# A change to a kernel

A Trainium2 kernel in raw Bass. Each change is traced through the code before it is run; then its result is given, and at the end why.

## The inputs

From the reference program:

~~~python
kernel_name = 'mk_xattn_seq_d1_seqx_r4_33b51e'
~~~

The reference program's inputs, by name, type and shape:

~~~text
x: float32 [8, 512, 512]
ctx_2048: float32 [8, 1601, 512]
L0_xattn_ln1_w: float32 [512]
L0_xattn_ln1_b: float32 [512]
L0_xattn_ln2_w: float32 [512]
L0_xattn_ln2_b: float32 [512]
L0_xattn_maa_x: float32 [512]
L0_xattn_maa_w: float32 [512]
L0_xattn_maa_k: float32 [512]
L0_xattn_maa_v: float32 [512]
L0_xattn_maa_r: float32 [512]
L0_xattn_maa_g: float32 [512]
L0_xattn_maa_w1: float32 [512, 160]
L0_xattn_maa_w2: float32 [5, 32, 512]
L0_xattn_time_decay: float32 [512]
L0_xattn_decay_w1: float32 [512, 64]
L0_xattn_decay_w2: float32 [64, 512]
L0_xattn_faaaa: float32 [32, 16, 1]
L0_xattn_Wr: float32 [512, 512]
L0_xattn_Wk: float32 [512, 512]
L0_xattn_Wv: float32 [512, 512]
L0_xattn_Wg: float32 [512, 512]
L0_xattn_Wo: float32 [512, 512]
L0_xattn_gn_w: float32 [512]
L0_xattn_gn_b: float32 [512]
L0_xattn_fmaa_k: float32 [512]
L0_xattn_fmaa_r: float32 [512]
L0_xattn_fWk: float32 [512, 512]
L0_xattn_fWr: float32 [512, 512]
L0_xattn_fWv: float32 [512, 512]
~~~

## The kernel

This version passes the check below. Parts that the changes do not touch are left out, as marked.

~~~python
from contextlib import ExitStack
import numpy as np
import concourse.bass as bass
from concourse import mybir
F32 = mybir.dt.float32
BF16 = mybir.dt.bfloat16
ALU = mybir.AluOpType
ACT = mybir.ActivationFunctionType
P = 128
BATCH, T, C = 8, 512, 512
HEAD = 16
EPS = 1e-5
G = C // P
TILES = T // P
HG = P // HEAD
J4 = 4
SLOTS = HEAD // 2
LORA = 32
DECAY = 64
KINDS = ("w", "k", "v", "r", "g")
VECS = ("ln1_w", "ln1_b", "ln2_w", "ln2_b", "maa_x", "maa_w", "maa_k", "maa_v", "maa_r", "maa_g",
        "time_decay", "faaaa", "gn_w", "gn_b", "fmaa_k", "fmaa_r")
BIG = ("Wv", "Wk", "Wr", "Wg", "Wo", "fWr", "fWk", "fWv")
SMALL = ("vecs", "lora1", "lora2", "dec1", "second", "ident", "sel_v", "sel_r", "ones",
         "avg", "center", "states", "s0")
MIX_ORDER = ("w", "v", "k", "r", "g")
MULS = len(KINDS) * G
STACK = 3 * J4 * 16
ACT_JOBS = 5 * G + 2 * G + 2 + 2 + TILES + G
DVE_JOBS = MULS + 2 * TILES
PROJECTIONS = {
    0: [(0, 1, "v")], 1: [(0, 1, "k")], 2: [(0, 1, "w")], 3: [(0, 1, "r")], 7: [(0, 0, "g"), (0, 1, "g")],
    8: [(0, 2, "v")], 9: [(0, 2, "k")], 10: [(0, 2, "w"), (0, 2, "r"), (0, 2, "g")],
    16: [(0, 3, "v")], 18: [(0, 3, "r")], 19: [(0, 3, "k")], 20: [(0, 3, "w")],
    25: [(1, 0, "v")], 26: [(1, 0, "k")], 27: [(0, 3, "g"), (1, 0, "w")], 29: [(1, 0, "r")],
}
MIX_AT = {4: "g", 22: "w", 23: "v", 24: "k", 25: "r"}
OUT_AT = {5: (0, 1), 6: (2, 3)}
RECEPTANCE_AT = {11: (0, 1), 12: (2, 3)}
KEY_AT = {13: (0, 1), 14: (2, 3)}
VALUE_AT = {15: (0, 1), 16: (2,), 17: (3,)}
TOTAL_AT = {16: (0, 1), 17: (2, 3)}
LN2_NORM, LN2_TRANSPOSE, KEY_MIX, RECEPTANCE_MIX = 7, 8, 9, 10
LN1_STATS, LN1_NORM, LN1_TRANSPOSE, LOW_RANK_IN, LOW_RANK, DECAY_SLOT = 16, 17, 18, 19, 21, 24
FINISH = {"centre": 1, "variance": 2, "rs": 2, "normalise": 3, "affine": 4, "gated": 4,
          "diagonal": 5, "head_sums": 6, "diagonal_v": 7}
REDUCE_FIRST = ()
STATE_BUF = [i % 3 for i in range(SLOTS)]
STATE_AGO = [2, 2, 5] + [3] * (SLOTS - 3)
def projections(b, slot, more):
    return [(b + ahead, g, kind) for ahead, g, kind in PROJECTIONS.get(slot, ()) if more or not ahead]
class Banks:
    def __init__(self, banks, jobs_per_row):
        self.banks, self.jobs, self.n, self.loop = banks, jobs_per_row, 0, 0
        self.read = [None, None]
    def take(self, read_sem=None, value=None, per_row=None):
        at = self.n % 2
        self.n += 1
        free, self.read[at] = self.read[at], (read_sem, value, per_row)
        return self.banks[at], self.loop + self.n, free
    def enter(self, b):
        self.first, self.loop, self.kept = self.n, (b - 1) * self.jobs, list(self.read)
        if self.read[0]:
            self.read = [(sem, value + (b - 1) * per, per) if per is not None else None for sem, value, per in self.read]
    def leave(self):
        assert self.n - self.first == self.jobs and self.jobs % 2 == 0
        rows = BATCH - 2
        self.n, self.loop = self.first + rows * self.jobs, 0
        if self.kept[0] and self.kept[0][2] is not None:
            assert all(a[0] is k[0] for a, k in zip(self.read, self.kept))
            self.read = [(sem, value + rows * per, per) for sem, value, per in self.kept]
def wait(eng, sem, value):
    if isinstance(value, int) and value <= 0:
        return
    eng.wait_ge(sem, value)
def rows_done(b, ahead):
    return min(b + ahead + 1, BATCH) if isinstance(b, int) else b + ahead + 1
def build(nc, dram, out):
    with ExitStack() as ctx:
        def sb(name, shape, dt=F32):
            return ctx.enter_context(nc.sbuf_tensor(name, shape, dt))
        def psum(name):
            return ctx.enter_context(nc.psum_tensor(name, [P, T], F32))
        def sem(name):
            return ctx.enter_context(nc.semaphore(name))
        W = {n: sb(f"W_{n}", [P, G, C]) for n in BIG}
        small = {n: sb(f"c_{n}", dram[n].shape, dram[n].dtype) for n in SMALL}
        vecs = small["vecs"]
        eps, half = sb("eps", [P, 1]), sb("half", [P, 1])
        wait_carrier = sb("wait_carrier", [P, 1])
        half_gn = sb("half_gn", [P, 2, G])
        def vec(name, c):
            return vecs[:, VECS.index(name), c:c + 1]
        bufA = sb("bufA", [P, TILES, C])
        bufB = sb("bufB", [P, G, T + 1])
        bufD = sb("bufD", [P, G, T])
        x1 = sb("x1", [P, TILES, C])
        mixed = {k: sb(f"mixed_{k}", [P, G, T]) for k in "kvrg"}
        mixed["w"] = bufA
        xxx = bufA
        t4 = sb("t4", [P, T])
        tanhs = sb("tanhs", [DECAY + LORA, T])
        td, tg = tanhs[0:DECAY, :], tanhs[DECAY:DECAY + LORA, :]
        stats, mv, sd = ({n: sb(f"{name}{n}", shape) for n in (1, 2)} for name, shape in
                         (("stats", [P, TILES, 6]), ("mv", [P, TILES, 2]), ("sd", [P, TILES])))
        pk, pr, pv, pw = (sb(n, [P, 2, T]) for n in ("pk", "pr", "pv", "pw"))
        gate = sb("gate", [P, G, T])
        v_hi, v_mid, v_lo = (sb(n, [P, T], BF16) for n in ("v_hi", "v_mid", "v_lo"))
        v_stack = sb("v_stack", [3 * 32, 2, J4, T], BF16)
        state = sb("state", [P, 3, 2, T + 1])
        diag = sb("diag", [P, T])
        fin_y = sb("fin_y", [P, T])
        fin_s = sb("fin_s", [P, T])
        yg = sb("yg", [P, G, T])
        ps_bc = [psum("ps_bc0"), psum("ps_bc1")]
        ps_y, ps_f = psum("ps_y"), psum("ps_f")
        ps_a = [psum("ps_a0"), psum("ps_a1")]
        ps_d = [psum("ps_d0"), psum("ps_d1")]
        big_in = {n: sem(f"{n}_in") for n in BIG}
        small_in, x_in, res_in, out_stored = sem("small_in"), sem("x_in"), sem("res_in"), sem("out_stored")
        stack_in = [sem("stack_in0"), sem("stack_in1")]
        consts_set = sem("consts_set")
        a_full, d_full = sem("a_full"), sem("d_full")
        bc_full, kv_set, s0_set, scan_set, rs_set, red_done = map(
            sem, ("bc_full", "kv_set", "s0_set", "scan_set", "rs_set", "red_done"))
        k_set, r_set, v_set, e_set, w_set, th_set, gate_set = map(
            sem, ("k_set", "r_set", "v_set", "e_set", "w_set", "th_set", "gate_set"))
        vhi_set, vrest_set, vmid_set, vlo_set = map(sem, ("vhi_set", "vrest_set", "vmid_set", "vlo_set"))
        diag_set, diag_full, dv_set, y_set, cen_full, yc_set, sq_set, var_full = map(
            sem, ("diag_set", "diag_full", "dv_set", "y_set", "cen_full", "yc_set", "sq_set", "var_full"))
        gsd_set, grs_set, yn_set, z_set, yg_set = map(sem, ("gsd_set", "grs_set", "yn_set", "z_set", "yg_set"))
        ln_stats, ln_aggr, ln_sd, ln_rs, ln_norm, ln_out, ln_edge = (
            {n: sem(f"ln{n}_{name}") for n in (1, 2)}
            for name in ("stats", "aggr", "sd", "rs", "norm", "out", "edge"))
        sx_set, xxx_set, t_set, mul_set, mix_set, td_set = map(
            sem, ("sx_set", "xxx_set", "t_set", "mul_set", "mix_set", "td_set"))
        x1_set, sxc_set, xk_set, xr_set, rth_set, rr_set, relu_set, kk_set, rk_set, sum_set = map(
            sem, ("x1_set", "sxc_set", "xk_set", "xr_set", "rth_set", "rr_set", "relu_set", "kk_set", "rk_set",
                  "sum_set"))
        gate_bank = {}
        x_rows = dram["x"].rearrange("b (n p) c -> b p n c", p=P)
        out_rows = out.rearrange("b (n p) c -> b p n c", p=P)
        def stack_loaded(b, g):
            return STACK * (2 * b + g // 2 + 1)
        block = ctx.enter_context(nc.Block())
        @block.sync
        def _(sp):
            def load_x(b):
                if isinstance(b, int) and b < 2:
                    wait(sp, td_set, 2 * b)
                else:
                    wait(sp, relu_set, G * (b - 1))
                sp.dma_start(bufA[:, :, :], x_rows[b]).then_inc(x_in, 16)
            def load_residual(b):
                wait(sp, out_stored, 16 * TILES * b)
                sp.dma_start(x1[:, :, :], x_rows[b]).then_inc(res_in, 16)
            def stack(b, g):
                s = G * b + g
                for part, (src, ready) in enumerate(((v_hi, vhi_set), (v_mid, vmid_set), (v_lo, vlo_set))):
                    wait(sp, ready, s + 1)
                    for q in range(J4):
                        sp.dma_start(v_stack[32 * part:32 * part + 32, g % 2, q, :],
                                     src[32 * q:32 * q + 32, :]).then_inc(stack_in[g % 2], 16)
            def store(b):
                for n in range(TILES):
                    wait(sp, sum_set, TILES * b + n + 1)
                    sp.dma_start(out_rows[b, :, n, :], x1[:, n, :]).then_inc(out_stored, 16)
            def row(b, prev, more):
                stack(b, 1)
                stack(b, 2)
                if more:
                    load_x(b + 1)
                stack(b, 3)
                if prev:
                    store(b - 1)
                load_residual(b)
                if more:
                    stack(b + 1, 0)
            load_x(0)
            for n in SMALL:
                sp.dma_start(small[n][:], dram[n]).then_inc(small_in, 16)
            for n in BIG:
                sp.dma_start(W[n][:, :, :], dram[n]).then_inc(big_in[n], 16)
            stack(0, 0)
            row(0, False, True)
            with sp.Fori(1, BATCH - 1) as b:
                row(b, True, True)
            row(BATCH - 1, True, False)
            store(BATCH - 1)
            sp.wait_ge(out_stored, 16 * TILES * BATCH)
        @block.tensor
        def _(pe):
            a_banks, d_banks = Banks(ps_a, ACT_JOBS), Banks(ps_d, DVE_JOBS)
            def bank_of(banks, read_sem, value, per_row):
                dst, _, free = banks.take(read_sem, value, per_row)
                if free:
                    wait(pe, free[0], free[1])
                return dst
            def product(dst, lhs, rhs):
                for c in range(G):
                    last = nc.tensor.matmul(dst, lhs(c), rhs(c), start=(c == 0), stop=(c == G - 1))
                return last
            def transposes(n, b):
                pe.wait_ge(ln_norm[n], TILES * (b + 1))
                for c in range(G):
                    dst = bank_of(a_banks, ln_out[n], G * b + c + 1, G)
                    for t in range(TILES):
                        last = nc.tensor.transpose(dst[:, P * t:P * t + P], bufA[:, t, P * c:P * c + P],
                                                   small["ident"][:])
                    last.then_inc(a_full, 1)
            def low_rank(b):
                pe.wait_ge(xxx_set, G * (b + 1))
                dst = bank_of(a_banks, t_set, 2 * b + 1, 2)
                product(dst[:, :], lambda c: small["lora1"][:, c, 0:P], lambda c: xxx[:, c, :]).then_inc(a_full, 1)
                dst = bank_of(a_banks, t_set, 2 * b + 2, 2)
                product(dst[DECAY:DECAY + LORA, :], lambda c: small["lora1"][:, c, P:P + LORA],
                        lambda c: xxx[:, c, :]).then_inc(a_full, 1)
            def mixes(b, kind, chunks):
                f = KINDS.index(kind)
                if chunks[0] == 0:
                    pe.wait_ge(t_set, 2 * (b + 1))
                for c in chunks:
                    dst = bank_of(d_banks, mul_set, MULS * b + G * MIX_ORDER.index(kind) + c + 1, MULS)
                    if kind == "g":
                        lhs, rhs = small["second"][DECAY:DECAY + LORA, P * c:P * c + P], tg
                    else:
                        lhs, rhs = small["lora2"][LORA * f:LORA * f + LORA, P * c:P * c + P], t4[LORA * f:LORA * f + LORA, :]
                    nc.tensor.matmul(dst[:, :], lhs, rhs, start=True, stop=True).then_inc(d_full, 1)
            def decay(b):
                pe.wait_ge(mix_set, MULS * b + G)
                for h in range(2):
                    dst = bank_of(a_banks, td_set, 2 * b + h + 1, 2)
                    product(dst[0:DECAY, 0:T // 2], lambda c: small["dec1"][:, c, :],
                            lambda c: bufA[:, c, T // 2 * h:T // 2 * (h + 1)]).then_inc(a_full, 1)
            def project(b, g, kind):
                s = G * b + g
                cols = slice(P * g, P * g + P)
                read_sem = {"v": vhi_set, "k": k_set, "w": e_set, "r": r_set, "g": gate_set}[kind]
                dst = bank_of(a_banks, read_sem, s + 1, G)
                if kind == "g":
                    assert gate_bank.setdefault(g, dst) is dst
                if kind == "w":
                    pe.wait_ge(td_set, 2 * (b + 1))
                    last = nc.tensor.matmul(dst[:, :], small["second"][0:DECAY, cols], td, start=True, stop=True)
                else:
                    pe.wait_ge(mix_set, MULS * b + G * (MIX_ORDER.index(kind) + 1))
                    w = W["W" + kind]
                    last = product(dst[:, :], lambda c: w[:, c, cols], lambda c: mixed[kind][:, c, :])
                last.then_inc(a_full, 1)
            def broadcast(b, g, j):
                wait(pe, kv_set, (G * b + g) * HEAD + j - 1)
                nc.tensor.matmul(ps_bc[j % 2][:, :], small["sel_v"][:, j % J4, :],
                                 v_stack[:, g % 2, j // J4, :], start=True, stop=True).then_inc(bc_full, 1)
            def reduce(b, g, i):
                s = G * b + g
                pe.wait_ge(rs_set, SLOTS * s + i + 1)
                if i == 0:
                    wait(pe, y_set, s)
                for e in range(2):
                    j = 2 * i + e
                    q = j // J4
                    last = nc.tensor.matmul(ps_y[32 * q:32 * q + 32, :], small["sel_r"][:, j % J4, :],
                                            state[:, STATE_BUF[i], e, 0:T], start=(j % J4 == 0), stop=(j % J4 == J4 - 1))
                last.then_inc(red_done, 1)
            def reduce_last(b, g, i, prev):
                if i > 0:
                    reduce(b, g, i - 1)
                elif g > 0:
                    reduce(b, g - 1, SLOTS - 1)
                elif prev:
                    reduce(b - 1, G - 1, SLOTS - 1)
            def diagonal(s):
                pe.wait_ge(diag_set, s + 1)
                wait(pe, gsd_set, s)
                nc.tensor.matmul(ps_f[:, :], small["ones"][:], diag[:, :], start=True, stop=True).then_inc(diag_full, 1)
            def centre(s):
                pe.wait_ge(y_set, s + 1)
                nc.tensor.matmul(ps_f[:, :], small["center"][:], fin_y[:, :], start=True, stop=True).then_inc(cen_full, 1)
            def variance(s):
                pe.wait_ge(sq_set, s + 1)
                nc.tensor.matmul(ps_f[:, :], small["avg"][:], fin_s[:, :], start=True, stop=True).then_inc(var_full, 1)
            def out_proj(b, t):
                dst = bank_of(d_banks, x1_set, TILES * b + t + 1, TILES)
                pe.wait_ge(yg_set, G * (b + 1))
                product(dst[:, :], lambda c: yg[:, c, P * t:P * t + P], lambda c: W["Wo"][:, c, :]).then_inc(d_full, 1)
            def receptance(b, t):
                dst = bank_of(a_banks, rth_set, TILES * b + t + 1, TILES)
                pe.wait_ge(xr_set, G * (b + 1))
                product(dst[:, :], lambda c: bufD[:, c, P * t:P * t + P], lambda c: W["fWr"][:, c, :]).then_inc(a_full, 1)
            def key(b, f):
                dst = bank_of(a_banks, relu_set, G * b + f + 1, G)
                pe.wait_ge(xk_set, G * (b + 1))
                product(dst[:, :], lambda c: W["fWk"][:, c, P * f:P * f + P], lambda c: bufA[:, c, :]).then_inc(a_full, 1)
            def value(b, t):
                dst = bank_of(d_banks, rk_set, TILES * b + t + 1, TILES)
                pe.wait_ge(kk_set, G * (b + 1))
                product(dst[:, :], lambda c: bufD[:, c, P * t:P * t + P], lambda c: W["fWv"][:, c, :]).then_inc(d_full, 1)
            def row(b, prev, more):
                for slot in range(G * SLOTS):
                    g, i = divmod(slot, SLOTS)
                    s = G * b + g
                    finish = g > 0 or prev
                    if i == 0:
                        pe.wait_ge(stack_in[g % 2], stack_loaded(b, g))
                    broadcast(b, g, 2 * i)
                    broadcast(b, g, 2 * i + 1)
                    if slot in REDUCE_FIRST:
                        reduce_last(b, g, i, prev)
                    if finish and i == FINISH["variance"]:
                        variance(s - 1)
                    kind = MIX_AT.get(slot)
                    mix = kind and (more or kind == "g")
                    if mix:
                        mixes(b + (kind != "g"), kind, (0, 1))
                    if prev:
                        for t in OUT_AT.get(slot, ()):
                            out_proj(b - 1, t)
                        for t in RECEPTANCE_AT.get(slot, ()):
                            receptance(b - 1, t)
                        for f in KEY_AT.get(slot, ()):
                            key(b - 1, f)
                        for t in VALUE_AT.get(slot, ()):
                            value(b - 1, t)
                    if more and slot == LOW_RANK:
                        low_rank(b + 1)
                    if more and slot == DECAY_SLOT:
                        decay(b + 1)
                    for at in projections(b, slot, more):
                        project(*at)
                    if finish and i == FINISH["centre"]:
                        centre(s - 1)
                    if i == FINISH["head_sums"]:
                        diagonal(s)
                    if prev and slot == LN2_TRANSPOSE:
                        transposes(2, b - 1)
                    if more and slot == LN1_TRANSPOSE:
                        transposes(1, b + 1)
                    if mix:
                        mixes(b + (kind != "g"), kind, (2, 3))
                    if slot not in REDUCE_FIRST:
                        reduce_last(b, g, i, prev)
            pe.wait_ge(small_in, 16 * len(SMALL))
            transposes(1, 0)
            low_rank(0)
# ... lines 345 to 347 left out
            mixes(0, "k", range(G))
            pe.wait_ge(big_in["Wv"], 16)
            project(0, 0, "v")
            mixes(0, "r", range(G))
            project(0, 0, "w")
            pe.wait_ge(big_in["Wk"], 16)
            project(0, 0, "k")
            pe.wait_ge(big_in["Wr"], 16)
            project(0, 0, "r")
            pe.wait_ge(big_in["Wg"], 16)
            row(0, False, True)
            for n in ("Wo", "fWr", "fWk", "fWv"):
                pe.wait_ge(big_in[n], 16)
            with pe.Fori(1, BATCH - 1) as b:
                a_banks.enter(b)
# ... lines 363 to 381 left out
        def _(act):
            banks = Banks(ps_a, ACT_JOBS)
            def job():
                src, number, _ = banks.take()
                act.wait_ge(a_full, number)
                return src
            def norm_sd(n, b):
                act.wait_ge(ln_aggr[n], TILES * (b + 1))
                nc.scalar.activation(sd[n][:, :], mv[n][:, :, 1], ACT.Sqrt, bias=eps[:, :]).then_inc(ln_sd[n], 1)
            def norm_out(n, b):
                if n == 1:
                    wait(act, mix_set, MULS * b)
                    wait(act, sum_set, TILES * (b - 1))
                else:
                    act.wait_ge(mix_set, MULS * rows_done(b, 1))
                for c in range(G):
                    src = job()
                    nc.scalar.activation(bufB[:, c, 1:T + 1], src[:, :], ACT.Identity, bias=vec(f"ln{n}_b", c),
                                         scale=vec(f"ln{n}_w", c)).then_inc(ln_out[n], 1)
            def low_rank(b):
                wait(act, mul_set, MULS * b)
                nc.scalar.activation(t4[:, :], job()[:, :], ACT.Tanh).then_inc(t_set, 1)
                nc.scalar.activation(tg, job()[DECAY:DECAY + LORA, :], ACT.Tanh).then_inc(t_set, 1)
            def decay(b):
                wait(act, e_set, G * b)
                for h in range(2):
                    nc.scalar.activation(tanhs[0:DECAY, T // 2 * h:T // 2 * (h + 1)], job()[0:DECAY, 0:T // 2],
                                         ACT.Tanh).then_inc(td_set, 1)
            def project(b, g, kind):
                s, par = G * b + g, g % 2
                src = job()
                if kind == "v":
                    wait(act, dv_set, s - 1)
                    nc.scalar.activation(pv[:, par, :], src[:, :], ACT.Copy).then_inc(v_set, 1)
                    wait(act, bc_full, HEAD * (s - 1))
                    if isinstance(s, int) and s == 0:
                        pass
                    elif g > 0:
                        act.wait_ge(stack_in[(g - 1) % 2], stack_loaded(b, g - 1))
                    else:
                        act.wait_ge(stack_in[1], stack_loaded(b - 1, G - 1))
                    nc.scalar.activation(v_hi[:, :], src[:, :], ACT.Copy).then_inc(vhi_set, 1)
                elif kind == "k":
                    wait(act, kv_set, HEAD * (s - 1))
                    wait(act, diag_set, s - 1)
                    nc.scalar.activation(pk[:, par, :], src[:, :], ACT.Copy).then_inc(k_set, 1)
                elif kind == "r":
                    wait(act, rs_set, SLOTS * (s - 1))
                    wait(act, diag_set, s - 1)
                    act.wait_ge(vlo_set, s + 1)
                    nc.scalar.activation(pr[:, par, :], src[:, :], ACT.Copy).then_inc(r_set, 1)
                elif kind == "w":
                    wait(act, scan_set, HEAD * (s - 1))
                    nc.scalar.activation(pw[:, par, :], src[:, :], ACT.Exp, bias=vec("time_decay", g)).then_inc(e_set, 1)
                    act.wait_ge(e_set, s + 1)
                    nc.scalar.activation(pw[:, par, :], pw[:, par, :], ACT.Exp, scale=-1.0).then_inc(w_set, 1)
                else:
                    wait(act, yg_set, s + 1 - G)
                    nc.scalar.activation(gate[:, g, :], src[:, :], ACT.Tanh, scale=0.5).then_inc(th_set, 1)
            def v_middle(s, g):
                act.wait_ge(vrest_set, s + 1)
                nc.scalar.activation(v_mid[:, :], pr[:, g % 2, :], ACT.Copy).then_inc(vmid_set, 1)
            def centred(s):
                act.wait_ge(cen_full, s + 1)
                nc.scalar.activation(fin_y[:, :], ps_f[:, :], ACT.Copy).then_inc(yc_set, 1)
                wait(act, yn_set, s)
                nc.scalar.activation(fin_s[:, :], ps_f[:, :], ACT.Square).then_inc(sq_set, 1)
            def group_sd(s):
                act.wait_ge(var_full, s + 1)
                nc.scalar.activation(fin_s[:, :], ps_f[:, :], ACT.Sqrt, bias=eps[:, :]).then_inc(gsd_set, 1)
            def group_affine(s, g):
                act.wait_ge(yn_set, s + 1)
                nc.scalar.activation(fin_y[:, :], fin_y[:, :], ACT.Identity, bias=half_gn[:, 1, g:g + 1],
                                     scale=half_gn[:, 0, g:g + 1]).then_inc(z_set, 1)
            def receptance(b, t):
                nc.scalar.activation(bufB[:, t, 0:T], job()[:, :], ACT.Tanh, scale=0.5).then_inc(rth_set, 1)
                act.wait_ge(rth_set, TILES * b + t + 1)
                nc.scalar.activation(bufB[:, t, 0:T], bufB[:, t, 0:T], ACT.Identity, bias=half[:, :],
                                     scale=0.5).then_inc(rr_set, 1)
            def key(b, f):
                if f == 0:
                    act.wait_ge(rth_set, TILES * (b + 1))
                nc.scalar.activation(bufD[:, f, :], job()[:, :], ACT.Relu).then_inc(relu_set, 1)
                act.wait_ge(relu_set, G * b + f + 1)
                nc.scalar.activation(bufD[:, f, :], bufD[:, f, :], ACT.Square).then_inc(kk_set, 1)
            def row(b, prev, more):
                for slot in range(G * SLOTS):
                    g, i = divmod(slot, SLOTS)
                    s = G * b + g
                    finish = g > 0 or prev
                    if finish and i == FINISH["affine"]:
                        group_affine(s - 1, (g - 1) % G)
                    if finish and i == FINISH["variance"]:
                        group_sd(s - 1)
                    if prev:
                        if slot == LN2_NORM - 1:
                            norm_sd(2, b - 1)
                        for t in RECEPTANCE_AT.get(slot, ()):
                            receptance(b - 1, t)
                        for f in KEY_AT.get(slot, ()):
                            key(b - 1, f)
                    if more and slot == LN1_NORM - 1:
                        norm_sd(1, b + 1)
                    if more and slot == LOW_RANK:
                        low_rank(b + 1)
                    if more and slot == DECAY_SLOT:
                        decay(b + 1)
                    for row_, group, kind in projections(b, slot - 1, more):
                        if kind == "v":
                            v_middle(G * row_ + group, group)
                    for at in projections(b, slot, more):
                        project(*at)
                    if finish and i == FINISH["centre"]:
                        centred(s - 1)
                    if prev and slot == LN2_TRANSPOSE:
                        norm_out(2, b - 1)
                    if more and slot == LN1_TRANSPOSE:
                        norm_out(1, b + 1)
            act.wait_ge(small_in, 16 * len(SMALL))
            act.wait_ge(consts_set, 3)
            norm_sd(1, 0)
# ... lines 503 to 510 left out
            with act.Fori(1, BATCH - 1) as b:
                banks.enter(b)
                row(b, True, True)
            banks.leave()
            last = BATCH - 1
            row(last, True, False)
            centred(G * BATCH - 1)
            group_sd(G * BATCH - 1)
            group_affine(G * BATCH - 1, G - 1)
            norm_sd(2, last)
            norm_out(2, last)
            for t in range(TILES):
                receptance(last, t)
            for f in range(G):
                key(last, f)
        @block.vector
        def _(dve):
            banks = Banks(ps_d, DVE_JOBS)
            def job():
                src, number, _ = banks.take()
                dve.wait_ge(d_full, number)
                return src
            def pair(b, g, i):
                s, par, two = G * b + g, g % 2, state[:, STATE_BUF[i]]
                if i == 0:
                    dve.wait_ge(k_set, s + 1)
                wait(dve, red_done, SLOTS * s + i + 1 - STATE_AGO[i])
                nc.vector.tensor_copy(two[:, :, 0], small["s0"][:, b, g, 2 * i:2 * i + 2]).then_inc(s0_set, 1)
                for e in range(2):
                    dve.wait_ge(bc_full, HEAD * s + 2 * i + e + 1)
                    nc.vector.tensor_tensor(two[:, e, 1:T + 1], ps_bc[e][:, :], pk[:, par, :], ALU.mult)\
                        .then_inc(kv_set, 1)
                if i == 0:
                    dve.wait_ge(w_set, s + 1)
                dve.wait_ge(s0_set, SLOTS * s + i + 1)
                for e in range(2):
                    dve.wait_ge(kv_set, HEAD * s + 2 * i + e + 1)
                    nc.vector.tensor_tensor_scan(two[:, e, 1:T + 1], pw[:, par, :], two[:, e, 1:T + 1],
                                                 two[:, e, 0:1], ALU.mult, ALU.add).then_inc(scan_set, 1)
            def diagonal(b, g):
                s, par = G * b + g, g % 2
                dve.wait_ge(r_set, s + 1)
                wait(dve, y_set, s)
                nc.vector.scalar_tensor_tensor(diag[:, :], pr[:, par, :], vec("faaaa", g), pk[:, par, :],
                                               ALU.mult, ALU.mult).then_inc(diag_set, 1)
            def diagonal_v(b, g):
                s = G * b + g
                dve.wait_ge(diag_full, s + 1)
                dve.wait_ge(v_set, s + 1)
                nc.vector.tensor_tensor(diag[:, :], ps_f[:, :], pv[:, g % 2, :], ALU.mult).then_inc(dv_set, 1)
            def sum_y(s):
                dve.wait_ge(red_done, SLOTS * (s + 1))
                dve.wait_ge(dv_set, s + 1)
                wait(dve, yg_set, s)
                nc.vector.tensor_tensor(fin_y[:, :], ps_y[:, :], diag[:, :], ALU.add).then_inc(y_set, 1)
            def group_rs(s):
                dve.wait_ge(gsd_set, s + 1)
                nc.vector.reciprocal(fin_s[:, :], fin_s[:, :]).then_inc(grs_set, 1)
            def gate_silu(b, g):
                dve.wait_ge(th_set, G * b + g + 1)
                nc.vector.scalar_tensor_tensor(gate[:, g, :], gate[:, g, :], 1.0,
                                               gate_bank[g][:, :], ALU.add, ALU.mult).then_inc(gate_set, 1)
            def norm_stats(n, src, b, t):
                nc.vector.bn_stats(stats[n][:, t, :], src[:, t, :]).then_inc(ln_stats[n], 1)
            def norm_aggr(n, b):
                dve.wait_ge(ln_stats[n], TILES * (b + 1))
                nc.vector.memset(wait_carrier[:, :], 0.0)
                for t in range(TILES):
                    nc.vector.bn_aggr(mv[n][:, t, :], stats[n][:, t, :]).then_inc(ln_aggr[n], 1)
            def norm(n, src, b):
                dve.wait_ge(ln_sd[n], b + 1)
                nc.vector.reciprocal(sd[n][:, :], sd[n][:, :]).then_inc(ln_rs[n], 1)
                dve.wait_ge(ln_rs[n], b + 1)
                if n == 2:
                    dve.wait_ge(td_set, 2 * rows_done(b, 1))
                for t in range(TILES):
                    nc.vector.tensor_scalar(bufA[:, t, :], src[:, t, :], mv[n][:, t, 0:1], sd[n][:, t:t + 1],
                                            ALU.subtract, ALU.mult).then_inc(ln_norm[n], 1)
            def shift(n, b, done):
                dve.wait_ge(ln_edge[n], b + 1)
                if n == 1:
                    wait(dve, rk_set, TILES * (b - 1))
                    wait(dve, mul_set, MULS * b)
                else:
                    dve.wait_ge(mul_set, MULS * rows_done(b, 1))
                for c in range(G):
                    dve.wait_ge(ln_out[n], G * b + c + 1)
                    nc.vector.tensor_tensor(bufD[:, c, :], bufB[:, c, 0:T], bufB[:, c, 1:T + 1], ALU.subtract)\
                        .then_inc(done, 1)
            def low_rank_in(b):
                dve.wait_ge(ln_out[1], G * (b + 1))
                for c in range(G):
                    dve.wait_ge(sx_set, G * b + c + 1)
                    nc.vector.scalar_tensor_tensor(xxx[:, c, :], bufD[:, c, :], vec("maa_x", c), bufB[:, c, 1:T + 1],
                                                   ALU.mult, ALU.add).then_inc(xxx_set, 1)
            def mixes(b, kind):
                if kind == "w":
                    dve.wait_ge(t_set, 2 * (b + 1))
                else:
                    wait(dve, {"v": vhi_set, "k": k_set, "r": r_set, "g": gate_set}[kind], G * b)
                for c in range(G):
                    src = job()
                    nc.vector.scalar_tensor_tensor(mixed[kind][:, c, :], src[:, :], vec(f"maa_{kind}", c), bufD[:, c, :],
                                                   ALU.add, ALU.mult).then_inc(mul_set, 1)
            def residual(b, t):
                if t == 0:
                    dve.wait_ge(res_in, 16 * (b + 1))
                src = job()
                nc.vector.tensor_tensor(x1[:, t, :], src[:, :], x1[:, t, :], ALU.add).then_inc(x1_set, 1)
                dve.wait_ge(x1_set, TILES * b + t + 1)
                norm_stats(2, x1, b, t)
            def channel_mix(b, name, into, done):
                for c in range(G):
                    if name == "fmaa_k":
                        dve.wait_ge(sxc_set, G * b + c + 1)
                    nc.vector.scalar_tensor_tensor(into[:, c, :], bufD[:, c, :], vec(name, c), bufB[:, c, 1:T + 1],
                                                   ALU.mult, ALU.add).then_inc(done, 1)
            def key_mix(b):
                dve.wait_ge(ln_out[2], G * (b + 1))
                channel_mix(b, "fmaa_k", bufA, xk_set)
            def receptance_mix(b):
                dve.wait_ge(xk_set, G * (b + 1))
                channel_mix(b, "fmaa_r", bufD, xr_set)
            def value(b, t):
                dve.wait_ge(rr_set, TILES * b + t + 1)
                src = job()
                nc.vector.tensor_tensor(bufB[:, t, 0:T], src[:, :], bufB[:, t, 0:T], ALU.mult).then_inc(rk_set, 1)
            def row(b, prev, more):
                for slot in range(G * SLOTS):
                    g, i = divmod(slot, SLOTS)
                    s = G * b + g
                    finish = g > 0 or prev
                    if finish and i == 1:
                        sum_y(s - 1)
                    pair(b, g, i)
                    if finish and i == FINISH["rs"]:
                        group_rs(s - 1)
                    if i == FINISH["diagonal"]:
                        diagonal(b, g)
                    if i == FINISH["diagonal_v"]:
                        diagonal_v(b, g)
                    for row_, group, kind in projections(b, slot, more):
                        if kind == "g":
                            gate_silu(row_, group)
                    kind = MIX_AT.get(slot)
                    if kind and (more or kind == "g"):
                        mixes(b + (kind != "g"), kind)
                    if prev:
                        for t in OUT_AT.get(slot, ()):
                            residual(b - 1, t)
                        if slot == LN2_NORM - 1:
                            norm_aggr(2, b - 1)
                        if slot == LN2_NORM:
                            norm(2, x1, b - 1)
                        if slot == KEY_MIX:
                            shift(2, b - 1, sxc_set)
                            key_mix(b - 1)
                        if slot == RECEPTANCE_MIX:
                            receptance_mix(b - 1)
                        for t in VALUE_AT.get(slot, ()):
                            value(b - 1, t)
                    if more and slot == LN1_STATS:
                        dve.wait_ge(x_in, 16 * (b + 2))
                        for t in range(TILES):
                            norm_stats(1, bufA, b + 1, t)
                        norm_aggr(1, b + 1)
                    if more and slot == LN1_NORM:
                        norm(1, bufA, b + 1)
                    if more and slot == LOW_RANK_IN:
                        shift(1, b + 1, sx_set)
                        low_rank_in(b + 1)
            nc.vector.memset(eps[:, :], EPS).then_inc(consts_set, 1)
            nc.vector.memset(half[:, :], 0.5).then_inc(consts_set, 1)
            dve.wait_ge(small_in, 16 * len(SMALL))
            n = VECS.index("gn_w")
            nc.vector.tensor_scalar(half_gn[:, :, :], vecs[:, n:n + 2, :], 0.5, None, ALU.mult).then_inc(consts_set, 1)
            dve.wait_ge(x_in, 16)
            for t in range(TILES):
                norm_stats(1, bufA, 0, t)
# ... lines 690 to 714 left out
        def _(pool):
            def read_out(b, g, i):
                s = G * b + g
                if i == 0:
                    pool.wait_ge(r_set, s + 1)
                pool.wait_ge(scan_set, HEAD * s + 2 * i + 2)
                nc.gpsimd.tensor_tensor(state[:, STATE_BUF[i], :, 0:T], state[:, STATE_BUF[i], :, 0:T],
                                        pr[:, g % 2, :].unsqueeze(1).to_broadcast([P, 2, T]), ALU.mult)\
                    .then_inc(rs_set, 1)
            def v_less_first(s, g):
                wait(pool, rs_set, SLOTS * (s - 1))
                wait(pool, diag_set, s - 1)
                pool.wait_ge(vhi_set, s + 1)
                nc.gpsimd.tensor_tensor(pr[:, g % 2, :], pv[:, g % 2, :], v_hi[:, :], ALU.subtract).then_inc(vrest_set, 1)
            def v_third(s, g):
                pool.wait_ge(vmid_set, s + 1)
                nc.gpsimd.tensor_tensor(v_lo[:, :], pr[:, g % 2, :], v_mid[:, :], ALU.subtract).then_inc(vlo_set, 1)
            def normalise_y(s):
                pool.wait_ge(grs_set, s + 1)
                nc.gpsimd.tensor_tensor(fin_y[:, :], fin_y[:, :], fin_s[:, :], ALU.mult).then_inc(yn_set, 1)
            def gated_y(b, g):
                s = G * b + g
                pool.wait_ge(z_set, s + 1)
                pool.wait_ge(gate_set, s + 1)
                if g == 0:
                    wait(pool, x1_set, TILES * b)
                nc.gpsimd.tensor_tensor(yg[:, g, :], fin_y[:, :], gate[:, g, :], ALU.mult).then_inc(yg_set, 1)
            def edge(n, b):
                if n == 1:
                    wait(pool, mix_set, MULS * b)
                    wait(pool, sum_set, TILES * (b - 1))
                else:
                    pool.wait_ge(mix_set, MULS * rows_done(b, 1))
                nc.gpsimd.tensor_copy(bufB[:, :, 0], small["states"][:, b, n - 1, :]).then_inc(ln_edge[n], 1)
            def mixes(b, kind):
                for c in range(G):
                    pool.wait_ge(mul_set, MULS * b + G * MIX_ORDER.index(kind) + c + 1)
                    nc.gpsimd.tensor_tensor(mixed[kind][:, c, :], mixed[kind][:, c, :], bufB[:, c, 1:T + 1], ALU.add)\
                        .then_inc(mix_set, 1)
            def total(b, t):
                pool.wait_ge(rk_set, TILES * b + t + 1)
                nc.gpsimd.tensor_tensor(x1[:, t, :], x1[:, t, :], bufB[:, t, 0:T], ALU.add).then_inc(sum_set, 1)
            def row(b, prev, more):
                for slot in range(G * SLOTS):
                    g, i = divmod(slot, SLOTS)
                    s = G * b + g
                    finish = g > 0 or prev
                    read_out(b, g, i)
                    if finish and i == FINISH["normalise"]:
                        normalise_y(s - 1)
                    if finish and i == FINISH["gated"]:
                        gated_y(*((b, g - 1) if g > 0 else (b - 1, G - 1)))
                    for row_, group, kind in projections(b, slot - 1, more):
                        if kind == "v":
                            v_third(G * row_ + group, group)
                    for row_, group, kind in projections(b, slot, more):
                        if kind == "v":
                            v_less_first(G * row_ + group, group)
                    kind = MIX_AT.get(slot)
                    if kind and (more or kind == "g"):
                        mixes(b + (kind != "g"), kind)
                    if prev and slot == LN2_TRANSPOSE:
                        edge(2, b - 1)
                    if prev:
                        for t in TOTAL_AT.get(slot, ()):
                            total(b - 1, t)
                    if more and slot == LN1_TRANSPOSE:
                        edge(1, b + 1)
            pool.wait_ge(small_in, 16 * len(SMALL))
            edge(1, 0)
            for kind in MIX_ORDER[:-1]:
# ... lines 786 to 798 left out
def kernel(**inputs):
    import ml_dtypes
    import concourse.bacc as bacc
    from concourse.bass_utils import run_bass_kernel_spmd
    a = {k.replace("L0_xattn_", ""): np.asarray(v) for k, v in inputs.items()}
    jh = np.arange(C).reshape(G, HG, HEAD).transpose(0, 2, 1).reshape(C)
    def chunks(w):
        return np.ascontiguousarray(w.reshape(-1, P, w.shape[1]).transpose(1, 0, 2))
    def channel_major(v):
        v = v.reshape(v.shape[:-1] + (G, P))
        return np.moveaxis(v, -1, 0)
    vectors = dict(a, faaaa=a["faaaa"].reshape(C), gn_w=a["gn_w"][jh], gn_b=a["gn_b"][jh])
    ctx_rows = a["ctx_2048"]
    eye, row, col = np.eye(P, dtype=np.float32), np.arange(P)[:, None], np.arange(P)[None, :]
    same_head = (row % HG == col % HG).astype(np.float32)
    arrays = {
        "x": a["x"],
        "vecs": np.stack([channel_major(vectors[n]) for n in VECS], axis=1),
        "lora1": chunks(a["maa_w1"]),
        "lora2": a["maa_w2"][:4].reshape(4 * LORA, C),
        "dec1": chunks(a["decay_w1"]),
        "second": np.concatenate([a["decay_w2"], a["maa_w2"][4]]),
        "ident": eye,
        "sel_v": np.stack([((np.arange(96)[:, None] % 32) == HG * jj + col // HEAD) for jj in range(J4)], axis=1)
        .astype(ml_dtypes.bfloat16),
        "sel_r": np.stack([(np.arange(32)[None, :] == HG * jj + row // HEAD) for jj in range(J4)], axis=1)
        .astype(np.float32),
        "ones": (row // HEAD == col % HG).astype(np.float32),
        "avg": same_head / HEAD,
        "center": eye - same_head / HEAD,
        "states": channel_major(ctx_rows[:, [1, 0]]),
        "s0": ctx_rows[:, 2:2 + HEAD].reshape(BATCH, G, P, HEAD).transpose(2, 0, 1, 3),
        "Wv": chunks(a["Wv"].T[:, jh]), "Wg": chunks(a["Wg"].T[:, jh]),
        "Wk": chunks(a["Wk"].T), "Wr": chunks(a["Wr"].T), "Wo": chunks(a["Wo"].T[jh]),
        "fWr": chunks(a["fWr"].T), "fWk": chunks(a["fWk"].T), "fWv": chunks(a["fWv"].T),
    }
    arrays = {k: np.ascontiguousarray(v) for k, v in arrays.items()}
    nc = bacc.Bacc("TRN2", target_bir_lowering=False, num_devices=1)
    dram = {n: nc.dram_tensor(f"in_{n}", v.shape, mybir.dt.from_np(v.dtype), kind="ExternalInput").ap()
            for n, v in arrays.items()}
    out = nc.dram_tensor("out_0", (BATCH, T, C), F32, kind="ExternalOutput").ap()
    build(nc, dram, out)
    r = run_bass_kernel_spmd(nc, [{f"in_{n}": v for n, v in arrays.items()}], core_ids=[0])
    return r.results[0]["out_0"]
~~~

## The check

Each version is built for the chip and then run in the instruction-level simulator with its race detector on. The run must end, and the outputs must be finite and agree with the reference within bounds. A version can fail by a data race, a semaphore race, a deadlock, NaN or inf, wrong values, a read of memory that it has not written, or a refusal by the build. The simulator fills memory that was never written with NaN and refuses most reads of bytes that still belong to an earlier tile. The race detector takes semaphore waits and drains, with what follows from them, as order. Queue order serves between TensorE's matmuls and transposes, except in the row-tile case below; on another engine it does not order a compute instruction's write after an earlier compute instruction's read, whatever the distance. It also counts as data races, when nothing orders them, two engines on one PSUM bank and 32-partition quadrant, reads included; two matmuls from different row tiles of one tiling mode into one bank and quadrant; and two Pool instructions in which different Q7 cores both read or both write the same 16 partitions, the cores being counted from each operand's start partition. A wait on an engine's compute instruction covers its earlier compute instructions. Most reads of SBUF or PSUM bytes last written under another tensor's name are refused, padding included.

## Change 1, to the kernel above

~~~diff
--- before.py
+++ after.py
@@ -21,8 +21,8 @@
 VECS = ("ln1_w", "ln1_b", "ln2_w", "ln2_b", "maa_x", "maa_w", "maa_k", "maa_v", "maa_r", "maa_g",
         "time_decay", "faaaa", "gn_w", "gn_b", "fmaa_k", "fmaa_r")
 BIG = ("Wv", "Wk", "Wr", "Wg", "Wo", "fWr", "fWk", "fWv")
-SMALL = ("vecs", "lora1", "lora2", "dec1", "second", "ident", "sel_v", "sel_r", "ones",
-         "avg", "center", "states", "s0")
+SMALL = ("vecs", "lora1", "lora2", "lora2g", "dec1", "dec2", "ident", "sel_v", "sel_r", "ones",
+         "avg", "center", "states")
 MIX_ORDER = ("w", "v", "k", "r", "g")
 MULS = len(KINDS) * G
 STACK = 3 * J4 * 16
@@ -99,8 +99,9 @@
         mixed["w"] = bufA
         xxx = bufA
         t4 = sb("t4", [P, T])
-        tanhs = sb("tanhs", [DECAY + LORA, T])
-        td, tg = tanhs[0:DECAY, :], tanhs[DECAY:DECAY + LORA, :]
+        tg = sb("tg", [P, P])
+        td = sb("td", [P, T // 2])
+        s0 = sb("s0", [P, G, HEAD])
         stats, mv, sd = ({n: sb(f"{name}{n}", shape) for n in (1, 2)} for name, shape in
                          (("stats", [P, TILES, 6]), ("mv", [P, TILES, 2]), ("sd", [P, TILES])))
         pk, pr, pv, pw = (sb(n, [P, 2, T]) for n in ("pk", "pr", "pv", "pw"))
@@ -117,7 +118,7 @@
         ps_a = [psum("ps_a0"), psum("ps_a1")]
         ps_d = [psum("ps_d0"), psum("ps_d1")]
         big_in = {n: sem(f"{n}_in") for n in BIG}
-        small_in, x_in, res_in, out_stored = sem("small_in"), sem("x_in"), sem("res_in"), sem("out_stored")
+        small_in, x_in, res_in, s0_in, out_stored = map(sem, ("small_in", "x_in", "res_in", "s0_in", "out_stored"))
         stack_in = [sem("stack_in0"), sem("stack_in1")]
         consts_set = sem("consts_set")
         a_full, d_full = sem("a_full"), sem("d_full")
@@ -151,6 +152,9 @@
                 else:
                     wait(sp, relu_set, G * (b - 1))
                 sp.dma_start(bufA[:, :, :], x_rows[b]).then_inc(x_in, 16)
+            def load_s0(b, g):
+                wait(sp, s0_set, SLOTS * (G * b + g + 1 - G))
+                sp.dma_start(s0[:, g, :], dram["s0"][:, b, g, :]).then_inc(s0_in, 16)
             def load_residual(b):
                 wait(sp, out_stored, 16 * TILES * b)
                 sp.dma_start(x1[:, :, :], x_rows[b]).then_inc(res_in, 16)
@@ -166,21 +170,28 @@
                     wait(sp, sum_set, TILES * b + n + 1)
                     sp.dma_start(out_rows[b, :, n, :], x1[:, n, :]).then_inc(out_stored, 16)
             def row(b, prev, more):
+                load_s0(b, G - 1)
                 stack(b, 1)
+                if more:
+                    load_s0(b + 1, 0)
                 stack(b, 2)
                 if more:
                     load_x(b + 1)
+                    load_s0(b + 1, 1)
                 stack(b, 3)
                 if prev:
                     store(b - 1)
                 load_residual(b)
                 if more:
+                    load_s0(b + 1, 2)
                     stack(b + 1, 0)
             load_x(0)
             for n in SMALL:
                 sp.dma_start(small[n][:], dram[n]).then_inc(small_in, 16)
             for n in BIG:
                 sp.dma_start(W[n][:, :, :], dram[n]).then_inc(big_in[n], 16)
+            for g in range(G - 1):
+                load_s0(0, g)
             stack(0, 0)
             row(0, False, True)
             with sp.Fori(1, BATCH - 1) as b:
@@ -213,8 +224,11 @@
                 dst = bank_of(a_banks, t_set, 2 * b + 1, 2)
                 product(dst[:, :], lambda c: small["lora1"][:, c, 0:P], lambda c: xxx[:, c, :]).then_inc(a_full, 1)
                 dst = bank_of(a_banks, t_set, 2 * b + 2, 2)
-                product(dst[DECAY:DECAY + LORA, :], lambda c: small["lora1"][:, c, P:P + LORA],
-                        lambda c: xxx[:, c, :]).then_inc(a_full, 1)
+                for c in range(G):
+                    for n in range(TILES):
+                        last = nc.tensor.matmul(dst[LORA * n:LORA * n + LORA, 0:P], small["lora1"][:, c, P:P + LORA],
+                                                xxx[:, c, P * n:P * n + P], start=(c == 0), stop=(c == G - 1))
+                last.then_inc(a_full, 1)
             def mixes(b, kind, chunks):
                 f = KINDS.index(kind)
                 if chunks[0] == 0:
@@ -222,16 +236,24 @@
                 for c in chunks:
                     dst = bank_of(d_banks, mul_set, MULS * b + G * MIX_ORDER.index(kind) + c + 1, MULS)
                     if kind == "g":
-                        lhs, rhs = small["second"][DECAY:DECAY + LORA, P * c:P * c + P], tg
+                        for n in range(TILES):
+                            rows = slice(LORA * n, LORA * n + LORA)
+                            last = nc.tensor.matmul(dst[:, P * n:P * n + P], small["lora2g"][rows, P * c:P * c + P],
+                                                    tg[rows, :], start=True, stop=True)
                     else:
-                        lhs, rhs = small["lora2"][LORA * f:LORA * f + LORA, P * c:P * c + P], t4[LORA * f:LORA * f + LORA, :]
-                    nc.tensor.matmul(dst[:, :], lhs, rhs, start=True, stop=True).then_inc(d_full, 1)
+                        rows = slice(LORA * f, LORA * f + LORA)
+                        last = nc.tensor.matmul(dst[:, :], small["lora2"][rows, P * c:P * c + P], t4[rows, :],
+                                                start=True, stop=True)
+                    last.then_inc(d_full, 1)
             def decay(b):
                 pe.wait_ge(mix_set, MULS * b + G)
-                for h in range(2):
-                    dst = bank_of(a_banks, td_set, 2 * b + h + 1, 2)
-                    product(dst[0:DECAY, 0:T // 2], lambda c: small["dec1"][:, c, :],
-                            lambda c: bufA[:, c, T // 2 * h:T // 2 * (h + 1)]).then_inc(a_full, 1)
+                dst = [bank_of(a_banks, td_set, 2 * b + h + 1, 2) for h in range(2)]
+                for c in range(G):
+                    for h in range(2):
+                        last = nc.tensor.matmul(dst[h][DECAY * h:DECAY * h + DECAY, 0:T // 2], small["dec1"][:, c, :],
+                                                xxx[:, c, T // 2 * h:T // 2 * (h + 1)], start=(c == 0), stop=(c == G - 1))
+                        if c == G - 1:
+                            last.then_inc(a_full, 1)
             def project(b, g, kind):
                 s = G * b + g
                 cols = slice(P * g, P * g + P)
@@ -241,7 +263,10 @@
                     assert gate_bank.setdefault(g, dst) is dst
                 if kind == "w":
                     pe.wait_ge(td_set, 2 * (b + 1))
-                    last = nc.tensor.matmul(dst[:, :], small["second"][0:DECAY, cols], td, start=True, stop=True)
+                    for h in range(2):
+                        rows = slice(DECAY * h, DECAY * h + DECAY)
+                        last = nc.tensor.matmul(dst[:, T // 2 * h:T // 2 * (h + 1)], small["dec2"][rows, cols], td[rows, :],
+                                                start=True, stop=True)
                 else:
                     pe.wait_ge(mix_set, MULS * b + G * (MIX_ORDER.index(kind) + 1))
                     w = W["W" + kind]
@@ -401,12 +426,12 @@
             def low_rank(b):
                 wait(act, mul_set, MULS * b)
                 nc.scalar.activation(t4[:, :], job()[:, :], ACT.Tanh).then_inc(t_set, 1)
-                nc.scalar.activation(tg, job()[DECAY:DECAY + LORA, :], ACT.Tanh).then_inc(t_set, 1)
+                nc.scalar.activation(tg[:, :], job()[:, 0:P], ACT.Tanh).then_inc(t_set, 1)
             def decay(b):
                 wait(act, e_set, G * b)
                 for h in range(2):
-                    nc.scalar.activation(tanhs[0:DECAY, T // 2 * h:T // 2 * (h + 1)], job()[0:DECAY, 0:T // 2],
-                                         ACT.Tanh).then_inc(td_set, 1)
+                    rows = slice(DECAY * h, DECAY * h + DECAY)
+                    nc.scalar.activation(td[rows, :], job()[rows, 0:T // 2], ACT.Tanh).then_inc(td_set, 1)
             def project(b, g, kind):
                 s, par = G * b + g, g % 2
                 src = job()
@@ -533,9 +558,10 @@
             def pair(b, g, i):
                 s, par, two = G * b + g, g % 2, state[:, STATE_BUF[i]]
                 if i == 0:
+                    dve.wait_ge(s0_in, 16 * (s + 1))
                     dve.wait_ge(k_set, s + 1)
                 wait(dve, red_done, SLOTS * s + i + 1 - STATE_AGO[i])
-                nc.vector.tensor_copy(two[:, :, 0], small["s0"][:, b, g, 2 * i:2 * i + 2]).then_inc(s0_set, 1)
+                nc.vector.tensor_copy(two[:, :, 0], s0[:, g, 2 * i:2 * i + 2]).then_inc(s0_set, 1)
                 for e in range(2):
                     dve.wait_ge(bc_full, HEAD * s + 2 * i + e + 1)
                     nc.vector.tensor_tensor(two[:, e, 1:T + 1], ps_bc[e][:, :], pk[:, par, :], ALU.mult)\
@@ -817,7 +843,8 @@
         "lora1": chunks(a["maa_w1"]),
         "lora2": a["maa_w2"][:4].reshape(4 * LORA, C),
         "dec1": chunks(a["decay_w1"]),
-        "second": np.concatenate([a["decay_w2"], a["maa_w2"][4]]),
+        "lora2g": np.tile(a["maa_w2"][4], (TILES, 1)),
+        "dec2": np.tile(a["decay_w2"], (2, 1)),
         "ident": eye,
         "sel_v": np.stack([((np.arange(96)[:, None] % 32) == HG * jj + col // HEAD) for jj in range(J4)], axis=1)
         .astype(ml_dtypes.bfloat16),
~~~

### Trace

1. The hunks, in order.
   - SMALL: `second` and `s0` leave; `lora2g` and `dec2` enter, so 13 names remain 13.
   - SBUF: `tanhs` is replaced by `tg` [128,128], `td` [128,256] and `s0` [128,4,16].
   - Semaphores: `s0_in` is new.
   - SP: `load_s0` is added at the start and in `row`.
   - PE `low_rank`: the g part goes to four 32-partition output strips of one `ps_a` bank.
   - PE `mixes`: kind "g" becomes four K=32 matmuls into one `ps_d` bank.
   - PE `decay`: two halves on output partitions 0:64 and 64:128, in two banks.
   - PE `project` "w": two K=64 matmuls into one `ps_a` bank.
   - ACT: `low_rank` and `decay` shapes follow.
   - DVE `pair`: waits on `s0_in` and copies from the new `s0`.
   - Host: `lora2g` and `dec2` are tiled copies.

2. Names and space. `lora2g` is `np.tile([32,512],(4,1))` = [128,512]; `dec2` is `np.tile([64,512],(2,1))` = [128,512]. Both are loaded by the SMALL loop, and PE waits `small_in` 16*13. Per partition, `tanhs` 2048, `second` 2048 and the old `s0` 8*4*16*4 = 2048 go; 512 + 1024 + 256 + 2048 + 2048 come. The total shrinks by 256 bytes.

3. Does `low_rank` put four open groups in one bank illegally? Each matmul has K=128 and M=32 and writes `dst[32n:32n+32, 0:128]`. The row tile is the full array and the column tiles differ. The Trainium skill's PSUM page makes the start clear bank × written quadrants, so start at n=1 leaves quadrant 0 alone. The groups do not disturb each other. PE completes matmuls in program order, so the increment on the last covers all 16. ACT then reads `job()[:, 0:P]`, all four quadrants written.

4. Is `tg` laid out as its reader expects? Strip n holds time 128n to 128n+127 for the 32 low-rank channels. `mixes` "g" pairs `tg[32n:32n+32,:]` with the same partitions of `lora2g`, output columns 128n on. Values agree. Overwriting: row b's ACT `low_rank` waits `mul_set >= 20*b`, which covers the g products of row b-1.

5. `decay`: `dst[0]` gets partitions 0:64 and `dst[1]` partitions 64:128, each 256 columns, K=128. Different banks, different column tiles, one row group. Both banks are taken first; the jobs freeing them were issued earlier, so no circular wait arises. `xxx` is `bufA`, the mixed "w" buffer as before, and the `mix_set` wait remains. ACT reads `job()[rows, 0:256]`, exactly the written part, and writes `td[rows,:]`. The wait `e_set >= 4*b` covers row b-1's readers of `td`.

6. `project` "w": do its two matmuls share a bank across row tiles? The lines:
   `rows = slice(DECAY * h, DECAY * h + DECAY)`
   `nc.tensor.matmul(dst[:, T // 2 * h:T // 2 * (h + 1)], small["dec2"][rows, cols], td[rows, :], ...)`
   For h=0 operands start at partition 0, K=64; for h=1 at partition 64, K=64. The row position comes from where the operands start, so these are row tiles 0 and 64 of one 64-row mode. Both have M=128 and write all four quadrants of the same `dst`, columns 0:256 and 256:512. Disjoint columns do not help: the Trainium skill's PSUM page says different row tiles may not access one bank at the same time, with software left to synchronise. Between h=0 and h=1 there is no wait and no increment; `last.then_inc(a_full, 1)` follows both. Queue order does not serve across row tiles. The pair is therefore an unordered PSUM access, first met at `project(0, 0, "w")` before `row(0, ...)`, and again at every "w" projection: 32 in all.

7. `mixes` "g" has the same form with four tiles: rows 0, 32, 64, 96, K=32, all into `dst[:, 128n:128n+128]`, one bank, all quadrants. The only waits, on `t_set` and in `bank_of`, come ahead of n=0. So n=0..3 are mutually unordered. First trip at slot 4 of row 0, c=0.
   The old code used one row tile per bank use: the "k" chunks use rows 64:96 (f=1 gives 32:64, to correct that number) for every chunk, and between kinds the bank wait on `mul_set` passes through DVE's read, which had waited for `d_full`. That ordering survives between jobs but not inside one job.

8. `s0` overwrite. Load of group s waits `s0_set >= 8*(s-3)`; the previous occupant s-4 makes the count 8*(s-3) after its eight copies. For s=4 that is 8, for s=17 it is 112, for s=31 it is 224. Closed by the DVE increments on the copies themselves.

9. Can SP stall in a cycle? In row b, `load_s0(b,3)` needs groups through 4b-1 copied, before `stack(b,1)`, which group 4b+1 needs. `load_s0(b+1,0)` needs group 4b, before `stack(b,2)`. `load_s0(b+1,1)` needs group 4b+1, before `stack(b,3)`. `load_s0(b+1,2)` needs group 4b+2, before `stack(b+1,0)`. Each wait is on groups whose stacks were already issued. No cycle.

10. Does `s0_in >= 16*(s+1)` identify its load? At the start, loads of groups 0, 1 and 2 are issued back to back with `SLOTS * (0 + g + 1 - 4)` = -24, -16, -8, so no waits. All increment one semaphore. The Trainium skill's DMA page warns that with several DMAs in flight on one semaphore, a later one's engine completions can fill an earlier count. `pair(0,0,0)` waits for 16 while up to 48 may arrive, and group 0 may not have landed. This is a semaphore race, also repeated when loads for later groups are outstanding.

11. Ranking. Step 10's wait follows DVE's prologue mixes, at the head of DVE's row 0. PE's second "w" matmul is issued after only the "r" mix matmuls, while DVE still has "r" chunks to combine. The two are close, but the bank conflict of step 6 tends to come first: the pair stands back to back on every schedule, has no ordering anywhere, and recurs in step 7. Lines 345 to 347 and 690 to 714 are left out, and they hold nothing that could come between the two matmuls of one call. The forecast is a data race from row tiles sharing a PSUM bank, with the semaphore race on `s0_in` as the second candidate.

Verdict before the run: it fails with a data race (chance of passing: 3 in 100).

### Result

The version failed with a data race.

~~~text
PsumBankConflict: PSUM bank conflict (core 0): PE WRITE(ps_a1) and the earlier PE WRITE(ps_a1) both use PSUM bank 5, partitions 0-31, and nothing orders them: the earlier instruction is PE instruction #65 and engine PE is only synchronized with PE instructions through #62. PSUM collision: two Tensor Engine matmuls from different row tiles (stationary operands at SBUF partitions 0 and 64, tiling mode 64x128) write the same PSUM bank quadrant (partitions 0-127 and 0-127) without ordering. The PE array runs different row tiles of one tiling mode concurrently; on trn2 this is NRT error 1004 (PSUM_COLLISION) at 4 or more fp32 columns per matmul and silently wrong sums at 1-2 columns.
Prior Instruction I-496 :  PE Matmult wait:S[td_set]>=2 out=[dt.float32@ps_a1_set:[[512, 128], [1, 256]]] in=[dt.float32@td_set:[[256, 64], [1, 256]], dt.float32@c_dec2_set:[[512, 64], [1, 128]]] start_tensor_calc=True stop_tensor_calc=True tile_size=(64, 128) tile_position=(0, 0) 
Current Instruction I-497 :  PE Matmult out=[dt.float32@ps_a1_set+256:[[512, 128], [1, 256]]] in=[dt.float32@td_set+16384:[[256, 64], [1, 256]], dt.float32@c_dec2_set+32768:[[512, 64], [1, 128]]] start_tensor_calc=True stop_tensor_calc=True tile_size=(64, 128) tile_position=(64, 0)  update:S[a_full]++1
~~~

## Trying a fix

Step 6 found it: I-496 and I-497, row tiles 0 and 64, write ps_a1 (bank 5) unordered. Step 7's four "g" strips repeat it. Each successor needs a completion wait; zero-padded full-height weights would cost space. Step 10's shared `s0_in` needs one semaphore per group.

~~~diff
--- before.py
+++ after.py
@@ -119,8 +119,10 @@
         ps_d = [psum("ps_d0"), psum("ps_d1")]
         big_in = {n: sem(f"{n}_in") for n in BIG}
-        small_in, x_in, res_in, s0_in, out_stored = map(sem, ("small_in", "x_in", "res_in", "s0_in", "out_stored"))
+        small_in, x_in, res_in, out_stored = map(sem, ("small_in", "x_in", "res_in", "out_stored"))
+        s0_in = [sem(f"s0_in{g}") for g in range(G)]
         stack_in = [sem("stack_in0"), sem("stack_in1")]
         consts_set = sem("consts_set")
         a_full, d_full = sem("a_full"), sem("d_full")
+        half_full, strip_full = sem("half_full"), sem("strip_full")
         bc_full, kv_set, s0_set, scan_set, rs_set, red_done = map(
             sem, ("bc_full", "kv_set", "s0_set", "scan_set", "rs_set", "red_done"))
@@ -155,5 +157,5 @@
             def load_s0(b, g):
                 wait(sp, s0_set, SLOTS * (G * b + g + 1 - G))
-                sp.dma_start(s0[:, g, :], dram["s0"][:, b, g, :]).then_inc(s0_in, 16)
+                sp.dma_start(s0[:, g, :], dram["s0"][:, b, g, :]).then_inc(s0_in[g], 16)
             def load_residual(b):
                 wait(sp, out_stored, 16 * TILES * b)
@@ -239,6 +241,10 @@
                         for n in range(TILES):
                             rows = slice(LORA * n, LORA * n + LORA)
+                            if n > 0:
+                                pe.wait_ge(strip_full, (TILES - 1) * (G * b + c) + n)
                             last = nc.tensor.matmul(dst[:, P * n:P * n + P], small["lora2g"][rows, P * c:P * c + P],
                                                     tg[rows, :], start=True, stop=True)
+                            if n < TILES - 1:
+                                last.then_inc(strip_full, 1)
                     else:
                         rows = slice(LORA * f, LORA * f + LORA)
@@ -266,6 +272,10 @@
                     for h in range(2):
                         rows = slice(DECAY * h, DECAY * h + DECAY)
+                        if h == 1:
+                            pe.wait_ge(half_full, s + 1)
                         last = nc.tensor.matmul(dst[:, T // 2 * h:T // 2 * (h + 1)], small["dec2"][rows, cols], td[rows, :],
                                                 start=True, stop=True)
+                        if h == 0:
+                            last.then_inc(half_full, 1)
                 else:
                     pe.wait_ge(mix_set, MULS * b + G * (MIX_ORDER.index(kind) + 1))
@@ -559,5 +569,5 @@
                 s, par, two = G * b + g, g % 2, state[:, STATE_BUF[i]]
                 if i == 0:
-                    dve.wait_ge(s0_in, 16 * (s + 1))
+                    dve.wait_ge(s0_in[g], 16 * (b + 1))
                     dve.wait_ge(k_set, s + 1)
                 wait(dve, red_done, SLOTS * s + i + 1 - STATE_AGO[i])
~~~

Each later row tile now waits for its predecessor's own increment: `half_full` reaches s + 1, and `strip_full` gains three per chunk, so its waits follow 3 * (4b + c) + n. Each `s0_in[g]` has one load in flight, because the next waits on `s0_set` after the copies. No SBUF is added, and six semaphores replace one. The main risk is a hidden fault behind the first, or a count that a left-out line upsets; neither looks likely. Chance of passing: 88 in 100.

The patched version passed the check.

The pass confirms that ordering the row tiles cures the bank fault with the strip layout kept; it was not run on a chip. It gives up the overlap of those tiles. "`s0_in` needs one semaphore per group" is too strong: only group 0's load lacked other cover, and four semaphores are one way to supply it. No run tested that hunk or the "g" waits alone. The row-tile rule asks for an order such as the "g" waits give, and group 0's load needs some cover, though not this one.

## Why change 1 failed

The deciding rule is the one that step 6 takes from the PSUM page, and the check applies it: different row tiles of one tiling mode may not write one bank and quadrant together. Disjoint columns do not help, and queue order does not serve. Before the change each bank job used one row tile, and the `bank_of` wait separated the jobs. A chip would be harmed: the page measured error 1004 at four or more fp32 columns; here there are 256.

The trace in hindsight. The forecast was right. Step 6 decided it and named this pair; step 7's "g" strips break the same rule, which the failing run did not reach.

Step 10 says "up to 48 may arrive". The load of group 3 has the value `SLOTS` * 0, which `wait` skips, and follows only the waits of `stack(0, 0)`, so 64 can. It also says "also repeated when loads for later groups are outstanding". Every load from group 1 on precedes a stack whose `stack_in` DVE awaited through `bc_full`, and strongly ordered increments cover the earlier load. Only group 0 lacked such cover. No run showed that race. The patched version covers it with a semaphore of its own.

To carry over. When two matmuls use different row tiles of one tiling mode, as when a short-K product is split over several operand start partitions, check whether they write one PSUM bank and quadrant with nothing that orders the second after the completion of the first.
